# A change to a kernel

A Trainium2 kernel in raw Bass. Each change is traced through the code before it is run; then its result is given, and at the end why.

## The inputs

The reference program's inputs, by name, type and shape:

~~~text
L0_attn_a_x: float32 [2, 1024, 128]
L0_attn_a_W_qk: float32 [128, 2048]
L0_attn_a_W_out: float32 [1024, 128]
L0_attn_b_W_in: float32 [128, 512]
L0_attn_b_b_in: float32 [512]
L0_attn_b_conv_w: float32 [256, 3]
L0_attn_b_conv_b: float32 [256]
L0_attn_b_W_dt: float32 [256, 64]
L0_attn_b_b_dt: float32 [64]
L0_attn_b_W_B: float32 [256, 64]
L0_attn_b_b_B: float32 [64]
L0_attn_b_W_C: float32 [256, 64]
L0_attn_b_b_C: float32 [64]
L0_attn_b_W_si: float32 [64, 256]
L0_attn_b_b_si: float32 [256]
L0_attn_b_D: float32 [256]
L0_attn_b_W_out: float32 [256, 128]
L0_attn_b_b_out: float32 [128]
L0_ffn_gate_w: float32 [128, 16]
L0_ffn_gate_b: float32 [16]
L0_ffn_shared_wg: float32 [128, 64]
L0_ffn_shared_wu: float32 [128, 64]
L0_ffn_shared_wd: float32 [64, 128]
L0_ffn_experts_wg: float32 [16, 128, 64]
L0_ffn_experts_wu: float32 [16, 128, 64]
L0_ffn_experts_wd: float32 [16, 64, 128]
~~~

## The kernel

This version passes the check below. Parts that the changes do not touch are left out, as marked.

~~~python
from contextlib import ExitStack
import concourse.bass as bass
from concourse import mybir
FP32 = mybir.dt.float32
F32R = mybir.dt.float32r
BF16 = mybir.dt.bfloat16
I32 = mybir.dt.int32
ALU = mybir.AluOpType
ACT = mybir.ActivationFunctionType
AX = mybir.AxisListType
P = 128
BATCH, SEQ, D = 2, 1024, 128
TOKENS = BATCH * SEQ
TILES = TOKENS // P
BANK = 512
GROUPS = TOKENS // BANK
PER = BANK // P
EPS = 1e-5
HEADS, DH = 16, 64
PAIRS = HEADS // 2
QT = SEQ // P
BETA = DH ** -0.5
MASKED = -3.0e38
EXPERTS, INTER = 16, 64
STEPS = EXPERTS // 2 + 1
INNER, STATE, TAPS = 256, 64, 3
def wait(eng, sem, value):
    if not isinstance(value, int) or value > 0:
        eng.wait_ge(sem, value)
def bcast(ap, n):
    return ap.unsqueeze(2).to_broadcast([ap.shape[0], ap.shape[1], n])
class Scope:
# ... lines 33 to 39 left out
    def sb(self, name, shape, dt=FP32):
        return self.stack.enter_context(self.nc.sbuf_tensor(f"{self.tag}_{name}", shape, dt))
    def ps(self, name, n=1):
        banks = [self.stack.enter_context(self.nc.psum_tensor(f"{self.tag}_{name}{i}", [P, BANK], FP32))
                 for i in range(n)]
        return banks if n > 1 else banks[0]
    def sem(self, name):
        return self.stack.enter_context(self.nc.semaphore(f"{self.tag}_{name}"))
# ... lines 48 to 60 left out
def layernorm_transposed(nc, s, k, load, banks, xn, sync_first, vector_first, gpsimd_work):
# ... lines 62 to 67 left out
    x_loaded = [s.sem(f"x_loaded{n}") for n in range(GROUPS)]
    small, varied, rooted, normed = s.sem("small"), s.sem("varied"), s.sem("rooted"), s.sem("normed")
    inverted = s.sem("inverted")
    transposed, high, low = s.sem("transposed"), s.sem("high"), s.sem("low")
# ... lines 72 to 83 left out
    def high_part(act, n):
        act.wait_ge(transposed, n + 1)
        act.activation(k.xhi[:, n * BANK:(n + 1) * BANK], tp[n % EARLY][:, :], ACT.Copy).then_inc(high, 1)
    def low_part(dve, n):
        dve.wait_ge(high, n + 1)
        c = slice(n * BANK, (n + 1) * BANK)
        dve.tensor_tensor(k.xlo[:, c], tp[n % EARLY][:, :], k.xhi[:, c].bitcast(FP32), ALU.subtract).then_inc(low, 1)
    with nc.Block() as block:
        @block.sync
        def _(sp):
# ... lines 94 to 96 left out
        def _(pool):
            gpsimd_work(pool)
        @block.vector
        def _(dve):
            count = [0]
            def statistics(n):
                dve.wait_ge(x_loaded[n], 16)
                count[0] = row_statistics(dve, grp(stats, n), grp(moments, n), grp(k.x, n), small, count[0], varied)
            def invert(n):
                dve.wait_ge(rooted, n + 1)
                dve.reciprocal(cols(rstd, n), cols(sd, n)).then_inc(inverted, 1)
            for n in range(EARLY):
                statistics(n)
            for n in range(EARLY):
                invert(n)
                norm(dve, n)
            for n in range(EARLY, GROUPS):
                statistics(n)
            vector_first(dve)
            for n in range(EARLY):
                low_part(dve, n)
            for n in range(EARLY, GROUPS):
                invert(n)
        @block.scalar
        def _(act):
            act.wait_ge(k.ident_made, 2)
            for n in range(GROUPS):
                act.wait_ge(varied, n + 1)
                act.activation(cols(sd, n), grp(moments, n)[:, :, 1], ACT.Sqrt, bias=k.eps[:, :]).then_inc(rooted, 1)
            for n in range(EARLY):
                high_part(act, n)
        @block.tensor
        def _(pe):
            for n in range(EARLY):
                turn(pe, n)
    def later(piece):
        def issue(eng):
            for n in range(EARLY, GROUPS):
                piece(eng, n)
        return issue
    return later(norm), later(turn), later(high_part), later(low_part), low
HALF = QT // 2
UNITS = PAIRS * BATCH
SLOTS = [[(0, 0, 4)], [(1, 1, 4), (3, 3, 4)], [(2, 2, 4), (6, 6, 8)], [(0, 4, 8)], [(1, 4, 8)], [(2, 4, 8)],
         [(3, 4, 8)], [(4, 4, 8)], [(5, 5, 8), (7, 7, 8)]]
NSLOT = len(SLOTS)
MAX_FILLS = [[(0, 0, 1, 0), (1, 0, 2, P)], [(3, 0, 4, 0)], [(2, 0, 3, 0)], [(4, 0, 4, 0)], [(5, 0, 4, 0)],
             [(6, 4, 7, 0)], [(6, 0, 4, 0)], [(7, 0, 4, 0)], [(4, 4, 5, 0), (5, 4, 6, P)], [(7, 4, 8, 0)]]
NMAX = len(MAX_FILLS)
BURSTS = [[(0, 0), (1, 0), (2, 0), (1, 1)], [(3, 0), (2, 1)], [(4, 0)], [(5, 0), (6, 0)], [(7, 0), (8, 0), (8, 1)]]
# ... lines 147 to 152 stand in the diff
NSUM = len(SUM_NEEDS)
HALF_SUMS = [4, NSUM]
SUMMED_AT = [1, 2, 5, 4, 4, 6, 7, 8, 10]
def ring_uses():
    uses = [("K", 0, 0), ("Q", 0, 0), ("T", 0, 0)] + [("M", 0, m) for m in range(NMAX)] + [("K", 1, 0)]
    for unit in range(UNITS):
        more = unit + 1 < UNITS
        for r, row in enumerate(ROUNDS):
            if r == 0 and more:
                uses.append(("T", unit + 1, 0))
            uses += [(what, unit if what == "S" else unit + 1, n) for what, n in row if what == "S" or more]
            if r == 0 and more:
                uses.append(("Q", unit + 1, 0))
            if r == NBURST - 1 and unit + 2 < UNITS:
                uses.append(("K", unit + 2, 0))
    return uses
def attention(nc, k, w_qk, load_x, load_w_out):
    uses = ring_uses()
    number = {use: i for i, use in enumerate(uses)}
    with Scope(nc, "at") as s:
        def two(name, dt=F32R):
            return [s.sb(f"{name}{u}", [P, SEQ], dt) for u in range(2)]
        qh, ql, kh, kl, m_rows = two("qh"), two("ql"), two("kh"), two("kl"), two("m_rows")
        probs = s.sb("probs", [P, 2, NSLOT * BANK])
        sums = k.x[:, :, :].rearrange("p t d -> p (t d)").rearrange("p (l q) -> p l q", l=2)
        k_nat = [s.sb(f"k_nat{u}", [P, QT, P]) for u in range(3)]
        k_t = k.room[:, 0:SEQ]
        w_raw = s.sb("w_raw", [P, 2, P])
        w_hi = [s.sb(f"w_hi{i}", [P, 2, P], F32R) for i in range(2)]
        w_lo = [s.sb(f"w_lo{i}", [P, 2, P], F32R) for i in range(2)]
        inv = [s.sb(f"inv{h}", [P, BANK]) for h in range(2)]
        half_max = s.sb("half_max", [P, 2, QT, 2])
        row_max = s.sb("row_max", [P, 2, DH])
# ... lines 186 to 192 stand in the diff
        consts, cleared = s.sem("consts"), s.sem("cleared")
        w_loaded, w_split = s.sem("w_loaded"), s.sem("w_split")
# ... lines 195 to 200 stand in the diff
        den_ready, ln_done, inv_done, out_used = s.sem("den_ready"), s.sem("ln_done"), s.sem("inv_done"), s.sem("out_used")
        wq_view = w_qk.rearrange("d (a c) -> d a c", a=2)
        def rows(l):
            return slice(DH * l, DH * l + DH)
        def pair(what, unit, n=0):
            return ring[number[(what, unit, n)] % 3]
        def pair_free(pe, what, unit, n=0):
            at = number[(what, unit, n)] - 3
            if at < 0:
                return
            before, u, m = uses[at]
            if before == "S":
                pe.wait_ge(exp_done, NSLOT * u + m + 1)
            if before == "M":
                pe.wait_ge(max_taken, NMAX * u + m + 1)
            if before == "K":
                pe.wait_ge(hi_done, 2 * u + 1)
            if before == "Q":
                pe.wait_ge(q_low, u + 1)
            if before == "T":
                pe.wait_ge(knat_done, u + 1)
        def at_slot(slot, seg=0):
            return slot * BANK + P * sum(b - a for _, a, b in SLOTS[slot][:seg])
        def part(slot, seg, a, b):
            at = at_slot(slot, seg) - P * SLOTS[slot][seg][1]
            return probs[:, :, at + a * P:at + b * P]
        def keys_low(eng, unit):
            eng.wait_ge(hi_done, 2 * unit + 1)
            eng.tensor_tensor(kl[unit % 2][:, :], k_t, kh[unit % 2][:, :].bitcast(FP32), ALU.subtract).then_inc(k_low, 1)
        def load_w(sp, p):
            wait(sp, w_split, 2 * p)
            sp.dma_start(w_raw[:, :, :], wq_view[:, :, p * P:(p + 1) * P]).then_inc(w_loaded, 16)
        def split_w(pool, p):
            pool.wait_ge(w_loaded, 16 * (p + 1))
            wait(pool, proj_ready, 4 * (p - 1))
            pool.tensor_copy(w_hi[p % 2][:, :, :], w_raw[:, :, :]).then_inc(w_split, 1)
            pool.wait_ge(w_split, 2 * p + 1)
            pool.tensor_tensor(w_lo[p % 2][:, :, :], w_raw[:, :, :], w_hi[p % 2][:, :, :].bitcast(FP32),
# ... lines 239 to 257 stand in the diff
            dve.memset(ones_r[:, :].bitcast(FP32), 1.0).then_inc(cleared, 1)
            dve.memset(ones[:, :], 1.0).then_inc(cleared, 1)
            dve.memset(row_max[:, :, :], 0.0).then_inc(cleared, 1)
            dve.memset(half_max[:, :, :, :], MASKED).then_inc(cleared, 1)
        room = k.attn_t[:, 0:TOKENS].rearrange("p (t d) -> p t d", t=TILES)
        norm_rest, turn_rest, high_rest, low_rest, x_low = layernorm_transposed(
            nc, s, k, load_x, [out_ps, misc], room,
            lambda sp: load_w(sp, 0), clear, set_up)
        with nc.Block() as block:
            @block.sync
            def _(sp):
                for p in range(1, PAIRS):
                    load_w(sp, p)
                sp.wait_ge(knat_ps_ready, UNITS)
                sp.wait_ge(k_low, UNITS)
                load_w_out(sp)
            @block.gpsimd
            def _(pool):
                def add_up(unit, n):
                    pool.wait_ge(exp_done, NSLOT * unit + SUM_NEEDS[n] + 1)
                    if unit and n == 0:
                        pool.wait_ge(den_ready, 2 * (2 * unit - 1))
                    if unit and n == HALF_SUMS[0]:
                        pool.wait_ge(den_ready, 2 * (2 * unit))
                    wait(pool, summed, NSUM * unit + n)
                    def add(a, b, left, right):
                        return pool.tensor_tensor(sums[:, :, a * P:b * P], left, right, ALU.add)
                    def more(a, b, slot, seg):
                        return add(a, b, sums[:, :, a * P:b * P], part(slot, seg, a, b))
                    if n == 0:
                        done = add(1, 4, part(0, 0, 1, 4), part(1, 0, 1, 4))
                    elif n == 1:
                        done = pool.tensor_copy(sums[:, :, 0:P], part(0, 0, 0, 1))
                    elif n == 2:
                        done = more(3, 4, 1, 1)
                    elif n == 3:
                        done = more(2, 4, 2, 0)
                    elif n == 4:
                        done = add(4, 8, part(3, 0, 4, 8), part(4, 0, 4, 8))
                    elif n == 5:
                        done = more(6, 8, 2, 1)
                    elif n == 6:
                        done = more(4, 8, 5, 0)
                    elif n == 7:
                        done = more(4, 8, 6, 0)
                    elif n == 8:
                        done = more(4, 8, 7, 0)
                    elif n == 9:
                        done = more(5, 8, 8, 0)
                    else:
                        done = more(7, 8, 8, 1)
                    done.then_inc(summed, 1)
                norm_rest(pool)
                keys_low(pool, 0)
                for unit in range(UNITS):
                    if unit % 2 == 0 and unit // 2 + 1 < PAIRS:
                        split_w(pool, unit // 2 + 1)
                    for n in range(NSUM):
                        add_up(unit, n)
            @block.scalar
            def _(act):
                def keys_high(unit):
                    act.wait_ge(proj_ready, 2 * unit + 1)
                    if unit:
                        act.wait_ge(knat_ps_ready, unit)
                        act.wait_ge(k_low, unit)
                    bank = pair("K", unit)[:, :, :].rearrange("p h c -> p (h c)")
                    act.activation(k_t, bank, ACT.Copy).then_inc(kt_done, 1)
                    act.activation(kh[unit % 2][:, :], bank, ACT.Copy).then_inc(hi_done, 1)
                def queries_high(unit):
                    act.wait_ge(proj_ready, 2 * unit + 2)
                    bank = pair("Q", unit)[:, :, :].rearrange("p h c -> p (h c)")
                    act.activation(qh[unit % 2][:, :], bank, ACT.Copy).then_inc(hi_done, 1)
                def natural_keys(unit):
                    act.wait_ge(knat_ps_ready, unit + 1)
                    for l in range(2):
                        last = act.activation(k_nat[unit % 3][:, :, rows(l)],
                                              pair("T", unit)[:, l, :].rearrange("p (t c) -> p t c", t=QT), ACT.Copy)
                    last.then_inc(knat_done, 1)
                def invert(g, half):
                    n = 2 * g + half
                    act.wait_ge(den_ready, 2 * n + 2)
                    wait(act, out_used, n - 1)
                    act.activation(inv[half][:, :], misc[:, :], ACT.Ln).then_inc(ln_done, 1)
# ... lines 342 to 348 stand in the diff
                    act.activation(probs[:, :, slot * BANK:(slot + 1) * BANK], pair("S", unit, slot)[:, :, :], ACT.Exp,
                                   scale=BETA).then_inc(exp_done, 1)
                act.preload_act_table_set("natural_log_exp_and_others")
                keys_high(0)
                queries_high(0)
                natural_keys(0)
                high_rest(act)
                keys_high(1)
                for unit in range(UNITS):
                    more = unit + 1 < UNITS
                    for r, row in enumerate(ROUNDS):
                        if r == 0 and more:
                            natural_keys(unit + 1)
                        if r == 1 and unit:
                            invert(unit - 1, 1)
                        if r == 3:
                            invert(unit, 0)
                        for what, slot in row:
                            if what == "S":
                                exponentials(unit, slot)
                        if r == 0 and more:
                            queries_high(unit + 1)
                        if r == NBURST - 1 and unit + 2 < UNITS:
                            keys_high(unit + 2)
                invert(UNITS - 1, 1)
            @block.vector
            def _(dve):
                def queries_low(unit):
                    dve.wait_ge(hi_done, 2 * unit + 2)
                    bank = pair("Q", unit)[:, :, :].rearrange("p h c -> p (h c)")
                    dve.tensor_tensor(ql[unit % 2][:, :], bank, qh[unit % 2][:, :].bitcast(FP32), ALU.subtract)\
                       .then_inc(q_low, 1)
                def maxima(unit, m):
                    dve.wait_ge(max_ready, 2 * (NMAX * unit + m) + 2)
                    for i, a, b, at in MAX_FILLS[m]:
                        w, out = (b - a) * P, int(a > 0)
                        if b <= i:
                            last = dve.reduce_max(half_max[:, :, i, out], pair("M", unit, m)[:, :, at:at + w], AX.X)
                            continue
                        for l in range(2):
                            sums_ps = pair("M", unit, m)[:, l, at:at + w]
                            last = dve.tensor_tensor_reduce(
                                out=sums_ps, in0=sums_ps, in1=after_query[:, BANK - w:BANK],
                                scale=1.0, scalar=MASKED, op0=ALU.add, op1=ALU.max,
                                accum_out=half_max[:, l, i, out:out + 1])
                    last.then_inc(max_taken, 1)
                def join_maxima(unit):
# ... lines 396 to 401 stand in the diff
                                      misc[:, 0:P].unsqueeze(1).to_broadcast([P, QT, P]), bcast(neg_pick[:, :], P), ALU.mult)\
                       .then_inc(rows_done, 1)
                def scale_out(g, half):
                    dve.wait_ge(inv_done, 2 * g + half + 1)
                    dve.wait_ge(av_done, 2 * (NBURST * g + (NBURST if half else 1)))
                    at = (g // BATCH) * TOKENS + (g % BATCH) * SEQ + half * BANK
# ... lines 408 to 414 stand in the diff
                    maxima(0, m)
                join_maxima(0)
                keys_low(dve, 1)
                for unit in range(UNITS):
                    more = unit + 1 < UNITS
                    for r, row in enumerate(ROUNDS):
# ... lines 421 to 431 stand in the diff
                            if more:
                                join_maxima(unit + 1)
                            if unit:
                                scale_out(unit - 1, 1)
                            if more:
                                max_rows(unit + 1)
                            if unit + 2 < UNITS:
                                keys_low(dve, unit + 2)
                for half in range(2):
                    scale_out(UNITS - 1, half)
            @block.tensor
            def _(pe):
                def project(unit, what):
                    p, a = unit // 2, int(what == "K")
                    pe.wait_ge(w_split, 2 * p + 2)
                    pair_free(pe, what, unit)
                    for half in range(2):
                        at = (unit % BATCH) * SEQ + half * BANK
                        c, out = slice(at, at + BANK), pair(what, unit)[:, half, :]
                        pe.matmul(out, w_hi[p % 2][:, a, :], k.xhi[:, c], start=True, stop=False)
                        pe.matmul(out, w_hi[p % 2][:, a, :], k.xlo[:, c], start=False, stop=False)
                        last = pe.matmul(out, w_lo[p % 2][:, a, :], k.xhi[:, c], start=False, stop=True)
                    last.then_inc(proj_ready, 1)
                def turn_keys(unit):
                    pe.wait_ge(kt_done, unit + 1)
                    pair_free(pe, "T", unit)
                    for j in range(QT):
                        for l in range(2):
                            last = pe.transpose(pair("T", unit)[:, l, j * DH:(j + 1) * DH], k_t[rows(l), j * P:(j + 1) * P],
                                                k.ident[rows(l), rows(l)])
                    last.then_inc(knat_ps_ready, 1)
                def max_scores(unit, m):
                    u, out = unit % 2, pair("M", unit, m)
                    pe.wait_ge(hi_done, 2 * unit + 2)
                    pair_free(pe, "M", unit, m)
                    for i, a, b, at in MAX_FILLS[m]:
                        for l in range(2):
                            last = pe.matmul(out[:, l, at:at + (b - a) * P], qh[u][rows(l), i * P:(i + 1) * P],
                                             kh[u][rows(l), a * P:b * P], start=True, stop=True)
                            if (i, a, b, at) == MAX_FILLS[m][-1]:
                                last.then_inc(max_ready, 1)
                def turn_max(unit):
                    pe.wait_ge(row_max_done, unit + 1)
                    wait(pe, ln_done, 2 * unit - 1)
                    for l in range(2):
                        pe.matmul(misc[rows(l), 0:P], row_max[:, l, :], k.ident[:, :], start=True, stop=True)\
                          .then_inc(rows_ps_ready, 1)
                def scores(unit, slot):
                    u, out = unit % 2, pair("S", unit, slot)
                    if slot == 0:
                        pe.wait_ge(rows_done, unit + 1)
                        pe.wait_ge(k_low, unit + 1)
                        pe.wait_ge(q_low, unit + 1)
                    pair_free(pe, "S", unit, slot)
                    for seg, (j, a, b) in enumerate(SLOTS[slot]):
                        q, keys, o = slice(a * P, b * P), slice(j * P, (j + 1) * P), at_slot(slot, seg) - slot * BANK
                        to = [out[:, l, o:o + (b - a) * P] for l in range(2)]
                        for l in range(2):
                            pe.matmul(to[l], kh[u][rows(l), keys], qh[u][rows(l), q], start=True, stop=False)
                        for l in range(2):
# ... lines 492 to 500 stand in the diff
                                last.then_inc(scores_ready, 1)
                def outputs(g, r):
                    if r == 0:
                        pe.wait_ge(knat_done, g + 1)
                        wait(pe, out_used, 2 * g)
                    if r == 1:
                        pe.wait_ge(out_used, 2 * g + 1)
                    pe.wait_ge(exp_done, NSLOT * g + max(slot for slot, _ in BURSTS[r]) + 1)
                    for slot, seg in BURSTS[r]:
                        j, a, b = SLOTS[slot][seg]
                        o = (a % HALF) * P
                        for l in range(2):
                            at = at_slot(slot, seg)
                            last = pe.matmul(out_ps[rows(l), o:o + (b - a) * P], k_nat[g % 3][:, j, rows(l)],
                                             probs[:, l, at:at + (b - a) * P], start=(j == 0),
                                             stop=((slot, seg) == BURSTS[r][-1] and r in (0, NBURST - 1)))
                            if (slot, seg) == BURSTS[r][-1]:
                                last.then_inc(av_done, 1)
                def denominators(g, half):
                    pe.wait_ge(summed, NSUM * g + HALF_SUMS[half])
                    if half:
                        pe.wait_ge(rows_done, min(g + 2, UNITS))
                    wait(pe, ln_done, 2 * g + half)
                    for l in range(2):
                        pe.matmul(misc[rows(l), :], ones[:, :], sums[:, l, half * BANK:(half + 1) * BANK],
                                  start=True, stop=True).then_inc(den_ready, 1)
# ... lines 527 to 533 stand in the diff
                        turn_rest(pe)
                    max_scores(0, m)
                pe.wait_ge(x_low, GROUPS)
                project(1, "K")
                for unit in range(UNITS + 1):
                    more = unit + 1 < UNITS
                    for r, row in enumerate(ROUNDS):
                        if r == 0 and unit < UNITS:
                            turn_max(unit)
                        if unit:
                            outputs(unit - 1, r)
                        if r == 1 and unit:
                            denominators(unit - 1, 1)
                        if unit == UNITS:
                            continue
                        if r == 3:
                            denominators(unit, 0)
                        if r == 0 and more:
                            turn_keys(unit + 1)
                        for what, n in row:
                            if what == "S":
                                scores(unit, n)
                            elif more:
                                max_scores(unit + 1, n)
                        if r == 0 and more:
                            project(unit + 1, "Q")
                        if r == NBURST - 1 and unit + 2 < UNITS:
                            project(unit + 2, "K")
RING = 2
BUFS = 3
SPREAD = 4
LAST = STEPS - 1
NSTEPS = STEPS * GROUPS
PREPARE = dict(statistics=-21, root=-17, norm=-14, residual=-13, turn=-12, high=-12,
               low=-12, logits=-10, sigmoid=-9, natural=-8, route1=-8, route2=-8, route3=-7, turn_w=-5, w_high=-5)
FINISH = dict(add_up=0, statistics=2, root=4, norm=5, turn=7, high=7, low=7)
FINISH_FIRST = dict(turn=8, high=8, low=8)
SOURCE_TILES = [[-23, -22.8, -22.6, -22.4], [-20, -19, -18, -13.5], [-13.4, -9, -7.9, -7.8], [-4.9, -4.8, -4.7, -4.6]]
SOURCE_ADDED = [-22, -12.5, -5.5, -1.3]
OWN = {0: dict(norm=-16, residual=-15, turn=-14, high=-13, low=-13, route2=-7, route3=-6),
       1: dict(norm=-5.8, residual=-6, turn=-4.5, high=-4, low=-4)}
ORDER = ["source", "add_up", "sigmoid"] + [p for p in PREPARE if p != "sigmoid"]
def agenda(pieces, with_finish, tiles=False):
    found = []
    for n in range(GROUPS):
        for piece in pieces:
            if piece == "source":
                found += [(at, piece, n, t) for t, at in enumerate(SOURCE_TILES[n])] if tiles else \
                    [(SOURCE_ADDED[n], piece, n, 0)]
            if piece in PREPARE:
                at = PREPARE[piece] + STEPS * n
                if piece == "root" and n == 1:
                    at = PREPARE["sigmoid"]
                at = OWN.get(n, {}).get(piece, at)
                found.append((at, piece, n, "prepare"))
            if piece in FINISH and (with_finish and n + 1 < GROUPS or piece == "add_up"):
                at = FINISH_FIRST.get(piece, FINISH[piece]) if n == 0 else FINISH[piece]
                found.append((at + STEPS * (n + 1), piece, n, "finish"))
    return sorted(found, key=lambda f: (f[0], ORDER.index(f[1])))
class GroupNorm:
    def __init__(self, s, tag):
        self.xn = s.sb(f"{tag}_xn", [P, PER, D])
        self.stats, self.moments = s.sb(f"{tag}_stats", [P, PER, 6]), s.sb(f"{tag}_moments", [P, PER, 2])
        self.sd, self.rstd = [s.sb(f"{tag}_{n}", [P, PER]) for n in ("sd", "rstd")]
        self.small, self.varied, self.rooted, self.normed, self.turned, self.high, self.low = [
            s.sem(f"{tag}_{n}") for n in ("small", "varied", "rooted", "normed", "turned", "high", "low")]
# ... lines 600 to 621 left out
def mixture(nc, tag, k, f, source, source_ready=None, load_x=None, weights=None, next_norm=False, store=None, ahead_of=None, first=None):
    with Scope(nc, tag) as s:
        g_ps, u_ps, acc, misc = s.ps("g", RING), s.ps("u", RING), s.ps("acc"), s.ps("misc", 2)
        src_ps = [g_ps[0], g_ps[1], u_ps[0], u_ps[1]]
        gate = [s.sb(f"gate{r}", [P, BANK]) for r in range(BUFS)]
        prod = [s.sb(f"prod{r}", [P, BANK]) for r in range(BUFS)]
        hid = [s.sb(f"hid{r}", [P, BANK]) for r in range(BUFS)]
        wb = [s.sb(f"wb{r}", [P, BANK]) for r in range(SPREAD)]
        wb_loaded = [s.sem(f"wb_loaded{r}") for r in range(SPREAD)]
        g_ready, u_ready = s.sem("g_ready"), s.sem("u_ready")
        gated, weighted = s.sem("gated"), s.sem("weighted")
        hid_ready, down_done, acc_used, stored = s.sem("hid_ready"), s.sem("down_done"), s.sem("acc_used"), s.sem("stored")
        x_loaded = [s.sem(f"x_loaded{n}") for n in range(GROUPS if load_x else 0)]
        sourced, added, summed = s.sem("sourced"), s.sem("added"), s.sem("summed")
        before, after = first or GroupNorm(s, "before"), GroupNorm(s, "after") if next_norm else None
        early = 1 if first else 0
        score_t = s.sb("score_t", [EXPERTS, BANK])
# ... lines 639 to 644 left out
        logit_ready, scored, nat_ready, nat_read = [s.sem(n) for n in ("logit_ready", "scored", "nat_ready", "nat_read")]
        route_step, w_ready, wt_ready, wt_done, wt_stored = [
            s.sem(n) for n in ("route_step", "w_ready", "wt_ready", "wt_done", "wt_stored")]
        wt_far = nc.dram_tensor(f"{tag}_wt_far", [2, EXPERTS, BANK], FP32)
        if weights:
# ... lines 650 to 652 left out
            loaded, split, padded, low_split, iota_made = [
                s.sem(n) for n in ("loaded", "split", "padded", "low_split", "iota_made")]
        def grp(t, n):
            return t[:, n * PER:(n + 1) * PER, :]
        def cols(n):
            return slice(n * BANK, (n + 1) * BANK)
        def interleave(pieces, emit, step, tiles=False):
            todo = [item for item in agenda(pieces, next_norm, tiles)
# ... lines 661 to 671 left out
        with nc.Block() as block:
            @block.tensor
            def _(pe):
# ... lines 675 to 753 left out
                interleave(("source", "turn", "logits", "natural", "turn_w"), emit, step, tiles=True)
            @block.scalar
            def _(act):
# ... lines 757 to 791 left out
            def _(dve):
# ... lines 793 to 810 left out
                def emit(piece, n, kind):
                    norm = before if kind == "prepare" else after
                    if piece == "source":
# ... lines 814 to 816 left out
                        dve.tensor_tensor(grp(k.x, n), grp(k.x, n),
                                          src_ps[n][:, :].rearrange("p (t d) -> p t d", t=PER), ALU.add)\
# ... lines 819 to 837 left out
                    elif piece == "route1":
# ... lines 839 to 848 left out
                        dve.tensor_tensor(den[:, :], top[:, :, 0], top[:, :, 1], ALU.add)
# ... lines 850 to 852 left out
                    elif piece == "route2":
                        dve.tensor_copy(at_f[:, :, :], at_top[:, :, 0:2].rearrange("p t r -> p r t"))
                        then(dve.reciprocal(rec[:, :], den[:, :]))
                        dve.tensor_tensor(share[:, :, :], top[:, :, 0:2].rearrange("p t r -> p r t"),
                                          rec[:, :].unsqueeze(1).to_broadcast([P, 2, PER]), ALU.mult)
                        then(dve.tensor_tensor(picked[:, :, :, :], f.iota[:, :, :].unsqueeze(1).to_broadcast([P, 2, PER, EXPERTS]),
                                               at_f[:, :, :].unsqueeze(3).to_broadcast([P, 2, PER, EXPERTS]), ALU.is_equal))
                    elif piece == "route3":
                        then(dve.tensor_tensor(parts[:, :, :, :], picked[:, :, :, :],
                                               share[:, :, :].unsqueeze(3).to_broadcast([P, 2, PER, EXPERTS]), ALU.mult))
                        wait(dve, wt_ready, n)
                        dve.tensor_tensor(w[:, :, :], parts[:, 0, :, :], parts[:, 1, :, :], ALU.add).then_inc(w_ready, 1)
                        if weights and n == 0:
                            for i, (lo, hi, src) in enumerate(((f.wg_lo, f.wg_hi, raw["wg"]), (f.wu_lo, f.wu_hi, raw["wu"]))):
# ... lines 867 to 869 left out
                    elif piece == "add_up":
                        dve.wait_ge(down_done, STEPS * (n + 1))
                        dve.wait_ge(summed, n + 1)
                        dve.tensor_tensor(grp(k.x, n), grp(k.xr, n),
                                          acc[:, :].rearrange("p (t d) -> p t d", t=PER), ALU.add).then_inc(acc_used, 1)
# ... lines 875 to 877 left out
            def _(pool):
                if weights:
# ... lines 880 to 884 left out
                    pool.iota(iota_i[:, :, :], pattern=[[0, PER], [1, EXPERTS]], base=0, channel_multiplier=0)\
# ... lines 886 to 897 left out
                def emit(piece, n, kind):
# ... lines 899 to 902 left out
                    pool.tensor_tensor(grp(k.xr, n), grp(k.x, n), before.xn[:, :, :], ALU.add).then_inc(summed, 1)
                interleave(("residual",), emit, step)
            if True:
                @block.sync
                def _(sp):
# ... lines 908 to 943 left out
class StateSpaceWeights:
    def __init__(self, s, ins):
        KT = INNER // P
        self.ins, self.loaded, self.w_in_loaded = ins, s.sem("ssm_loaded"), s.sem("ssm_w_in_loaded")
        self.scaled, self.split = s.sem("ssm_scaled"), s.sem("ssm_split")
# ... lines 949 to 1002 left out
SSM_BANKS = 4
def state_space(nc, k, v, z, source, first):
    KT = INNER // P
    LATE = GROUPS - 1
    with Scope(nc, "ss") as s:
# ... lines 1008 to 1013 left out
        sg = [room(TOKENS) for _ in range(KT)]
        xs = [room(TOKENS) for _ in range(KT)]
        sig = [room(BANK) for _ in range(2)]
        dt_t, decay, drive, state, y = [s.sb(n, [P, SEQ]) for n in ("dt_t", "decay", "drive", "state", "y")]
        rows = PER * BATCH
        y_c = s.sb("y_c", [P, 2, rows, STATE])
        yt = s.sb("yt", [P, SEQ])
        stats, moments = s.sb("stats", [P, 2, rows, 6]), s.sb("moments", [P, 2, rows, 2])
        sd, rstd = [s.sb(n, [P, 2, rows]) for n in ("sd", "rstd")]
        late = GroupNorm(s, "late")
        main_ready, main_sig, xs_done = s.sem("main_ready"), s.sem("main_sig"), s.sem("xs_done")
        gate_ready, gate_done = s.sem("gate_ready"), s.sem("gate_done")
        link, edged, summed_up = s.sem("link"), s.sem("edged"), s.sem("summed_up")
        ssm_ready, dt_done, skipped = s.sem("ssm_ready"), s.sem("dt_done"), s.sem("skipped")
        y_done, nat_ready = s.sem("y_done"), s.sem("nat_ready")
        varied, rooted, normed, yt_ready, yt_done = [
            s.sem(n) for n in ("varied", "rooted", "normed", "yt_ready", "yt_done")]
        out_ready, closed = s.sem("out_ready"), s.sem("closed")
        first_z, sourced, biased, added = s.sem("first_z"), s.sem("sourced"), s.sem("biased"), s.sem("added")
        number = {use: i for i, use in enumerate(SSM_USES)}
        def bank(what, i):
            if (what, i) not in number:
                return st_ps[1 + i - SETS]
            return ring[number[(what, i)] % SSM_BANKS]
        def bank_free(pe, what, i):
            if (what, i) not in number:
                pe.wait_ge(y_done, 2)
                return
            at = number[(what, i)] - SSM_BANKS
            if at >= 0:
                before, j = SSM_USES[at]
# ... lines 1045 to 1051 left out
        def tokens(b, h):
            return slice(b * SEQ + h * BANK, b * SEQ + (h + 1) * BANK)
        def half(h):
            return slice(h * BANK, (h + 1) * BANK)
        first_x = k.x[:, 0:PER, :]
        last_x = k.x[:, LATE * PER:(LATE + 1) * PER, :]
        last_cols = slice(LATE * BANK, (LATE + 1) * BANK)
        with nc.Block() as block:
            @block.gpsimd
            def _(pool):
                pool.wait_ge(v.loaded, v.count)
                pool.wait_ge(late.normed, 1)
                each = b_out[:, :].unsqueeze(1).to_broadcast([P, TILES, D])
                pool.tensor_tensor(k.x[:, :, :], k.x[:, :, :], each, ALU.add).then_inc(biased, 1)
                for i in range(2 * SETS):
                    h, b, c = tile(i)
                    pool.wait_ge(xs_done, i + 1)
                    pool.tensor_scalar(z[c][:, tokens(b, h)], xs[c][:, tokens(b, h)], v.skip[:, c:c + 1],
                                       b_si[:, c:c + 1], ALU.mult, ALU.add).then_inc(skipped, 1)
# ... lines 1071 to 1076 left out
            def _(pe):
                def main(i):
# ... lines 1079 to 1083 left out
                    for t in reversed(range(TAPS)):
                        back = TAPS - 1 - t
                        skip = 2 if h == 0 and back else 0
                        at = b * SEQ + h * BANK
                        o, r = out[:, skip:BANK], slice(at + skip - back, at + BANK - back)
# ... lines 1089 to 1109 left out
                def states(h):
                    if h:
                        pe.wait_ge(y_done, h)
                    for q, name in enumerate(("dt", "B", "C")):
# ... lines 1114 to 1120 left out
                def turn_y(h):
# ... lines 1122 to 1126 left out
                    for t in range(PER):
                        at = (h * PER + t) * P
                        last = pe.transpose(turn_ps[:, t * P:(t + 1) * P], y[:, at:at + P], k.ident[:, :])
# ... lines 1130 to 1174 left out
            def _(act):
                def use_main(i):
                    _, _, c = tile(i)
# ... lines 1178 to 1229 left out
            def _(dve):
# ... lines 1231 to 1235 left out
                def edges():
                    taps = v.tap_row[0:2, :, :]
                    dve.scalar_tensor_tensor(out=v.edge[:, :], in0=taps[:, :, 1], scalar=k.ident[0:2, 0:1],
                                             in1=taps[:, :, 0], op0=ALU.mult, op1=ALU.add).then_inc(edged, 1)
# ... lines 1240 to 1242 left out
                def biases():
                    w = v.conv_w
                    dve.tensor_tensor(v.bias[:, :], w[:, :, 0], w[:, :, 1], ALU.add).then_inc(summed_up, 1)
                    dve.wait_ge(summed_up, 1)
                    dve.tensor_tensor(v.bias[:, :], v.bias[:, :], w[:, :, 2], ALU.add).then_inc(summed_up, 1)
# ... lines 1248 to 1250 left out
                    dve.tensor_tensor(v.bias[:, :], v.bias[:, :], v.conv_b[:, :], ALU.add).then_inc(summed_up, 1)
                    dve.wait_ge(summed_up, 4)
                def silu(i):
                    h, b, c = tile(i)
                    dve.wait_ge(main_sig, i + 1)
                    dve.scalar_tensor_tensor(out=xs[c][:, tokens(b, h)], in0=bank("main", i)[:, :], scalar=v.bias[:, c:c + 1],
                                             in1=sig[i % 2], op0=ALU.add, op1=ALU.mult).then_inc(xs_done, 1)
                def scan(h):
                    r = half(h)
                    dve.wait_ge(dt_done, h + 1)
                    dve.tensor_scalar(decay[:, r], dt_t[:, r], -1.0, 1.0, ALU.mult, ALU.add)
                    dve.wait_ge(ssm_ready, 3 * h + 2)
                    then(dve.scalar_tensor_tensor(out=drive[:, r], in0=st_ps[1][:, :], scalar=b_s["B"][:, :],
                                                  in1=dt_t[:, r], op0=ALU.add, op1=ALU.mult))
                    first = 0.0 if h == 0 else state[:, BANK - 1:BANK]
                    then(dve.tensor_tensor_scan(state[:, r], decay[:, r], drive[:, r], first, ALU.mult, ALU.add))
                    dve.wait_ge(ssm_ready, 3 * h + 3)
                    dve.scalar_tensor_tensor(out=y[:, r], in0=st_ps[2][:, :], scalar=b_s["C"][:, :],
                                             in1=state[:, r], op0=ALU.add, op1=ALU.mult).then_inc(y_done, 1)
# ... lines 1270 to 1280 left out
                def add_out(i):
# ... lines 1282 to 1285 left out
                    dve.tensor_tensor(z[c][:, r], z[c][:, r], bank("out", i)[:, :], ALU.add).then_inc(closed, 1)
# ... lines 1287 to 1318 left out
                dve.tensor_tensor(first_x, first_x, st_ps[0][:, :].rearrange("p (t d) -> p t d", t=PER), ALU.add)\
# ... lines 1320 to 1329 left out
def hybrid_block_kernel(nc, ins, out):
# ... lines 1331 to 1334 left out
    with Scope(nc, "all") as s:
# ... lines 1336 to 1341 left out
        k.ident_made = ident_made = s.sem("ident_made")
        with nc.Block() as block:
            @block.gpsimd
            def _(pool):
# ... lines 1346 to 1348 left out
                pool.affine_select(out=k.ident[:, :], in_=k.ident[:, :], compare_op=ALU.not_equal, fill=1.0,
                                   base=0, pattern=[[-1, P]], channel_multiplier=1)
# ... lines 1351 to 1354 left out
        with Scope(nc, "a1") as a1:
            k.attn_t = a1.sb("attn_t", [P, PAIRS * BATCH * SEQ])
            k.room = a1.sb("room", [P, PAIRS * D])
            w_out_loaded = a1.sem("w_out_loaded")
# ... lines 1359 to 1364 left out
def rest(nc, k, r, ins, pick, load_x, w_out_loaded, out_view):
# ... lines 1366 to 1374 left out
    f.wt = r.sb("wt", [EXPERTS, BANK])
# ... lines 1376 to 1411 left out
~~~

## The check

Each version is built for the chip and then run in the instruction-level simulator with its race detector on. The run must end, and the outputs must be finite and agree with the reference within bounds. A version can fail by a data race, a semaphore race, a deadlock, NaN or inf, wrong values, a read of memory that it has not written, or a refusal by the build. The simulator fills memory that was never written with NaN and refuses most reads of bytes that still belong to an earlier tile. The race detector takes semaphore waits and drains, with what follows from them, as order. Queue order serves between TensorE's matmuls and transposes, except in the row-tile case below; on another engine it does not order a compute instruction's write after an earlier compute instruction's read, whatever the distance. It also counts as data races, when nothing orders them, two engines on one PSUM bank and 32-partition quadrant, reads included; two matmuls from different row tiles of one tiling mode into one bank and quadrant; and two Pool instructions in which different Q7 cores both read or both write the same 16 partitions, the cores being counted from each operand's start partition. A wait on an engine's compute instruction covers its earlier compute instructions. Most reads of SBUF or PSUM bytes last written under another tensor's name are refused, padding included.

## Change 1, to the kernel above

~~~diff
--- before.py
+++ after.py
@@ -147,6 +147,7 @@
 NBURST = len(BURSTS)
 ROUNDS = [[("S", 0)], [("S", 1), ("M", 0), ("S", 2), ("M", 1)], [("S", 3), ("M", 2), ("S", 4), ("M", 3), ("M", 4)],
           [("S", 5), ("M", 5), ("S", 6), ("M", 6), ("M", 7)], [("M", 8), ("S", 7), ("M", 9), ("S", 8)]]
+DIAGONAL = [slot for slot in range(NSLOT) if any(a == j for j, a, _ in SLOTS[slot])]
 FIRST_OF_HALF = {0: 0, 1: 1}
 BURST_OF = [max(r for r, b in enumerate(BURSTS) if any(s == slot for s, _ in b)) for slot in range(NSLOT)]
 SUM_NEEDS = [1, 0, 1, 2, 4, 2, 5, 6, 7, 8, 8]
@@ -186,7 +187,7 @@
         neg_pick = s.sb("neg_pick", [P, QT])
         ones_r = s.sb("ones_r", [P, P], F32R)
         ones = s.sb("ones", [P, DH])
-        eye2, mask2 = s.sb("eye2", [P, 2, P], BF16), s.sb("mask2", [P, 2, P], BF16)
+        late_key = s.sb("late_key", [P, P])
         after_query = s.sb("after_query", [P, BANK])
         ring = [s.stack.enter_context(nc.psum_tensor(f"at_ring{i}", [P, 2, BANK], FP32)) for i in range(3)]
         out_ps, misc = s.ps("out"), s.ps("misc")
@@ -195,6 +196,7 @@
         proj_ready, hi_done, kt_done = s.sem("proj_ready"), s.sem("hi_done"), s.sem("kt_done")
         k_low, q_low = s.sem("k_low"), s.sem("q_low")
         knat_ps_ready, knat_done = s.sem("knat_ps_ready"), s.sem("knat_done")
+        masked = s.sem("masked")
         max_ready, max_taken, row_max_done = s.sem("max_ready"), s.sem("max_taken"), s.sem("row_max_done")
         rows_ps_ready, rows_done = s.sem("rows_ps_ready"), s.sem("rows_done")
         scores_ready, exp_done, av_done, summed = s.sem("scores_ready"), s.sem("exp_done"), s.sem("av_done"), s.sem("summed_up")
@@ -239,19 +241,16 @@
                                ALU.subtract).then_inc(w_split, 1)
         def set_up(pool):
             split_w(pool, 0)
-            pool.memset(eye2[:, :, :], 0.0).then_inc(consts, 1)
-            pool.memset(mask2[:, :, :], 0.0).then_inc(consts, 1)
+            pool.memset(late_key[:, :], 0.0).then_inc(consts, 1)
             pool.memset(neg_pick[:, :], 0.0).then_inc(consts, 1)
             pool.memset(after_query[:, :], 0.0).then_inc(consts, 1)
-            pool.wait_ge(consts, 4)
+            pool.wait_ge(consts, 3)
             pool.affine_select(out=after_query[:, BANK - P:BANK], in_=after_query[:, BANK - P:BANK], compare_op=ALU.is_ge,
                                fill=MASKED, base=0, pattern=[[-1, P]], channel_multiplier=1).then_inc(consts, 1)
+            pool.affine_select(out=late_key[:, :], in_=late_key[:, :], compare_op=ALU.is_ge, fill=MASKED,
+                               base=0, pattern=[[1, P]], channel_multiplier=-1).then_inc(consts, 1)
             pool.wait_ge(consts, 5)
             for l in range(2):
-                pool.affine_select(out=eye2[rows(l), :, :], in_=eye2[rows(l), :, :], compare_op=ALU.not_equal, fill=1.0,
-                                   base=0, pattern=[[DH, 2], [-1, P]], channel_multiplier=1).then_inc(consts, 1)
-                pool.affine_select(out=mask2[rows(l), :, :], in_=mask2[rows(l), :, :], compare_op=ALU.is_ge, fill=MASKED,
-                                   base=0, pattern=[[DH, 2], [-1, P]], channel_multiplier=1).then_inc(consts, 1)
                 pool.affine_select(out=neg_pick[rows(l), :], in_=neg_pick[rows(l), :], compare_op=ALU.not_equal, fill=-1.0,
                                    base=0, pattern=[[-1, QT]], channel_multiplier=1).then_inc(consts, 1)
         def clear(dve):
@@ -342,7 +341,10 @@
                     act.wait_ge(ln_done, n + 1)
                     act.activation(inv[half][:, :], inv[half][:, :], ACT.Exp, scale=-1.0).then_inc(inv_done, 1)
                 def exponentials(unit, slot):
-                    act.wait_ge(scores_ready, 2 * (NSLOT * unit + slot) + 2)
+                    if slot in DIAGONAL:
+                        act.wait_ge(masked, len(DIAGONAL) * unit + DIAGONAL.index(slot) + 1)
+                    else:
+                        act.wait_ge(scores_ready, 2 * (NSLOT * unit + slot) + 2)
                     if unit:
                         act.wait_ge(av_done, 2 * (NBURST * (unit - 1) + BURST_OF[slot]) + 2)
                         act.wait_ge(summed, NSUM * (unit - 1) + SUMMED_AT[slot] + 1)
@@ -396,6 +398,13 @@
                     dve.wait_ge(max_taken, NMAX * (unit + 1))
                     wait(dve, rows_ps_ready, 2 * unit)
                     dve.reduce_max(row_max[:, :, 0:QT], half_max[:, :, :, :], AX.X).then_inc(row_max_done, 1)
+                def mask_scores(unit, slot):
+                    dve.wait_ge(scores_ready, 2 * (NSLOT * unit + slot) + 2)
+                    at = [(at_slot(slot, seg) - slot * BANK) // P for seg, (j, a, _) in enumerate(SLOTS[slot]) if a == j]
+                    tiles = pair("S", unit, slot)[:, :, :].rearrange("p l (s c) -> p l s c", c=P)
+                    own = tiles[:, :, 0:at[-1] + 1:max(at[-1], 1), :]
+                    dve.tensor_tensor(own, own, late_key[:, :].unsqueeze(1).unsqueeze(1).to_broadcast([P, 2, len(at), P]),
+                                      ALU.add).then_inc(masked, 1)
                 def max_rows(unit):
                     dve.wait_ge(rows_ps_ready, 2 * unit + 2)
                     dve.tensor_tensor(m_rows[unit % 2][:, :].rearrange("r (i q) -> r i q", i=QT),
@@ -408,7 +417,7 @@
                     dve.tensor_tensor(k.attn_t[:, at:at + BANK], out_ps[:, :], inv[half][:, :], ALU.mult)\
                        .then_inc(out_used, 1)
                 queries_low(0)
-                dve.wait_ge(consts, 11)
+                dve.wait_ge(consts, 7)
                 for m in range(NMAX):
                     if m == NMAX // 2:
                         low_rest(dve)
@@ -421,11 +430,14 @@
                         if r == 0:
                             if unit == 0:
                                 max_rows(0)
+                            mask_scores(unit, 0)
                             if unit:
                                 scale_out(unit - 1, 0)
                             if more:
                                 queries_low(unit + 1)
                         for what, m in row:
+                            if what == "S" and m in DIAGONAL and r:
+                                mask_scores(unit, m)
                             if what == "M" and more:
                                 maxima(unit + 1, m)
                         if r == NBURST - 1:
@@ -492,9 +504,6 @@
                             pe.matmul(to[l], kh[u][rows(l), keys], ql[u][rows(l), q], start=False, stop=False)
                         for l in range(2):
                             pe.matmul(to[l], kl[u][rows(l), keys], qh[u][rows(l), q], start=False, stop=False)
-                        for h in range(2 if a == j else 0):
-                            for l in range(2):
-                                pe.matmul(to[l][:, 0:P], mask2[rows(l), h, :], eye2[rows(l), h, :], start=False, stop=False)
                         for l in range(2):
                             last = pe.matmul(to[l], ones_r[rows(l), :], m_rows[u][rows(l), q], start=False, stop=True)
                             if seg + 1 == len(SLOTS[slot]):
@@ -527,7 +536,7 @@
                 project(0, "K")
                 project(0, "Q")
                 turn_keys(0)
-                pe.wait_ge(consts, 11)
+                pe.wait_ge(consts, 7)
                 pe.wait_ge(cleared, 4)
                 for m in range(NMAX):
                     if m == NMAX // 2:
~~~

### Trace

1. The diff, hunk by hunk.
 - `DIAGONAL` is new: the slots with a segment where `a == j`.
 - `eye2` and `mask2` (BF16) go. `late_key`, fp32 [P, P], comes.
 - A new semaphore `masked`.
 - `set_up`: three memsets, wait 3, two `affine_select`, wait 5, then the two `neg_pick` selects.
 - `exponentials`: diagonal slots wait on `masked`, the others still on `scores_ready`.
 - `mask_scores` is new: a vector in-place add on the ring's "S" banks.
 - The vector and tensor `consts` waits go from 11 to 7.
 - Vector loop: mask of slot 0 at r == 0, of the other diagonal slots inside the row loop.
 - `scores` loses its mask matmuls.

2. Does `consts` add up? Memsets of `late_key`, `neg_pick` and `after_query` give 3, and `pool.wait_ge(consts, 3)` has exactly those before it. The two selects give 5, and `wait_ge(consts, 5)` follows. The two `neg_pick` selects give 7. Vector and tensor both wait for 7, the final total, and only gpsimd increments. The `neg_pick` selects write disjoint partitions, 0-63 and 64-127, and their memset lies behind a wait. The count is exact.

3. Is `late_key` the right way round? The score matmul has `kh[...keys]` stationary and `qh[...q]` moving, so partitions are keys and columns queries. The select keeps 0 where `-p + q >= 0` and fills `MASKED` where key > query. The removed `mask2` filled where `p + 64h - c < 0`, with partition as query and column as key: the same set. It is memset over all of [P, P] before the select, so every byte is written under this name. Its 512 bytes per partition replace 1024.

4. Which slots and tiles?
 - Slot 0, (0,0,4): at = [0].
 - Slot 1, (1,1,4),(3,3,4): widths 3 and 1, at = [0, 3].
 - Slot 2, (2,2,4),(6,6,8): at = [0, 2].
 - Slots 3 to 6 have j = 0, 1, 2, 3 with a = 4: none.
 - Slot 7, (4,4,8): [0].
 - Slot 8, (5,5,8),(7,7,8): [0, 3].
 So `DIAGONAL` is [0, 1, 2, 7, 8]. The slices are 0:1:1, 0:4:3 and 0:3:2, selecting 1, 2 and 2 tiles, equal to `len(at)`. Each tile is the first 128 queries of its segment, the same columns as the old `to[l][:, 0:P]`.

5. Is the operand legal? `own` is [P, 2, n, 128] in PSUM, fp32, steps 512, up to 384, and 1; `late_key` is broadcast with steps 0, 0, 1. Three free dimensions are already written in `route2`'s `dve.tensor_tensor(picked...`. Only one tensor input is from PSUM, within the one-input limit the Trainium skill's PSUM page states, and the write is 4-byte. The step of 512 elements crosses into the next bank; the Trainium skill's SBUF page has VectorE PSUM reads and writes with such a 2 KiB step landing in the next bank of the same partition. Both operands start at partition 0. Output and in0 are identical patterns, so the update is plain in place.

6. Can values overflow? The bank holds score minus row maximum; adding -3.0e38 stays above -3.4e38 for any ordinary score, and `ACT.Exp` at scale 0.125 sees about -3.75e37 and gives 0. The old version added the same constant in PSUM. The final matmul with `ones_r` still carries `stop=True`, and the add comes after it, so the accumulation bits play no part.

7. Is the bank safe from collision? `mask_scores` waits for `2 * (NSLOT * unit + slot) + 2`, both last matmuls of that slot. ACT waits `masked` at `5 * unit + index + 1`; vector issues slots 0, 1, 2, 7, 8 in that order, so unit 0 gives 1 to 5, unit 7 gives 36 to 40, and unit 15 ends at 80. ACT's order after PE follows through vector's wait. PE reuses the pair after `exp_done`, which follows `masked`. Other PE and ACT work meanwhile is in other ring pairs, `out_ps` or `misc`.

8. Does the vector write follow every earlier vector read of the same pair? A previous "M" tenant was read by `maxima`, which increments `max_taken`; PE waited on it in `pair_free`, then wrote and incremented `scores_ready`, on which the mask waits. A "Q" tenant goes through `q_low`; an "S" tenant through `exp_done`. Older tenants follow by the chain, so the order rests on waits rather than on the queue.

9. Does moving vector into the exponential path close a cycle? Unit 0: `max_rows(0)` needs PE's `turn_max(0)`; PE then does `turn_keys(1)` and `scores(0, 0)`. The ring uses run K1, T1, S0, Q1, so S0 reuses M9, taken before the loop. `mask_scores(0, 0)` then runs, ACT exponentiates and calls `queries_high(1)`, and `queries_low(1)` follows. No wait points backwards.

10. Middle unit u, r = 0: the mask stands before `scale_out(u-1, 0)`. Does `scores(u, 0)` need that scale-out? PE before it does `turn_max(u)`, `outputs(u-1, 0)` with `out_used >= 2(u-1)` (set by `scale_out(u-2, 1)`, one unit earlier on vector), and `turn_keys`. The wait `out_used >= 2(u-1) + 1` comes only in `outputs(u-1, 1)`, after `scores(u, 0)`. S0's ring place was S8 of u-1, whose mask came in the previous r = 4. Thus the inserted wait cannot be the one that blocks.

11. r = 1: PE order is S1, M0, S2, M1; vector order is mask 1, maxima 0, mask 2, maxima 1. S1 reuses T, freed by `knat_done`; M0 reuses S0 (masked earlier); S2 reuses Q (`q_low` issued at r = 0); M1 reuses S1. r = 4: M8, S7, M9, S8 on both engines; S7 reuses M6, M9 reuses M7, S8 reuses M8. `project(u+2, "K")` reuses S7, needing mask 7, which vector issues before `join_maxima` and `max_rows(u+1)`. `denominators(u, 0)` at r = 3 needs exponentials up to slot 2, masked in r = 1. These all run forward.

12. Last unit, 15: no "M", "T", "Q" or "K" uses; S slots follow one another and each reuse needs the exponential three back, masked already where diagonal. The final `scale_out` calls follow all masks. PE's extra pass waits on `exp_done` only as before.

13. What went with the removed matmuls? No increment or wait. They were neither first nor last of an accumulation, and the remaining l = 0, 1 alternation keeps each row tile in its own bank. Left-out lines decide nothing here.

14. Weighing: no fault was found in counts, geometry, operands or ordering. The riskiest new access is the vector in-place add on the ring pair between PE and ACT; it is closed by `dve.wait_ge(scores_ready, ...+ 2)` before it and `act.wait_ge(masked, ...)` after it. Some doubt remains over how the builder treats the stepped slice. The forecast is a pass.

Verdict before the run: it passes the check (chance of passing: 93 in 100).

### Result

The version passed the check. It also gave the right result on a Trainium2 chip.

## Why change 1 passed

A near version deadlocked:

~~~text
DeadlockException: Deadlock detected!
simulate(): machine quiescent with 30 timeline(s) still parked — deadlock:
  core 0 I-1764: parked on SemWait { wait: SyncWait { sync_type: semaphore, id: 107, ant_name: Some("at_hi_done"), wait_mode: sem_ge_imm, wait_value: Some(4), wait_reg: None }, receive_overhead_ns: 7 }
  core 0 I-220: parked on SemWait { wait: SyncWait { sync_type: semaphore, id: 105, ant_name: Some("at_w_split"), wait_mode: sem_ge_imm, wait_value: Some(6), wait_reg: None }, receive_overhead_ns: 0 }
[cut]
~~~

From that version to this one:

~~~diff
--- before.py
+++ after.py
@@ -431,4 +431,5 @@
                             if unit == 0:
                                 max_rows(0)
+                            mask_scores(unit, 0)
                             if unit:
                                 scale_out(unit - 1, 0)
@@ -436,5 +437,5 @@
                                 queries_low(unit + 1)
                         for what, m in row:
-                            if what == "S" and m in DIAGONAL:
+                            if what == "S" and m in DIAGONAL and r:
                                 mask_scores(unit, m)
                             if what == "M" and more:
~~~

The riskiest place is the order of vector work at `r == 0`. ACT now runs `exponentials(unit, 0)`, which waits on `masked`, before `queries_high(unit + 1)`. Vector's `queries_low(unit + 1)` waits for the `hi_done` increment which that call gives.

The version holds because `mask_scores(unit, 0)` stands before `queries_low(unit + 1)`, and `and r` keeps the row loop from masking slot 0 a second time.

In the near version slot 0 was masked only in the row loop, after `queries_low(unit + 1)`. In unit 0, `keys_high(0)`, `queries_high(0)` and `keys_high(1)` bring `hi_done` to 3. `queries_low(1)` waits for 4, which only `queries_high(1)` gives; that call stands behind ACT's wait `masked >= 1`, and the mask stands behind `queries_low(1)`. The message shows I-1764 parked on `at_hi_done` at 4. It names no engine: likely this vector wait, though `max_scores(1, 0)` on the tensor engine waits for the same value. The `at_w_split` wait for 6 is likely `load_w(sp, 3)`, a consequence.

The deciding rule comes from the code: two in-order streams must not each wait for what the other issues later.

The trace in hindsight. The forecast was right. Step 9 decided it: mask, then exponentials and `queries_high(1)`, then `queries_low(1)`. It gives the order that holds, without showing that the opposite order blocks; step 10 adds that the mask needs no scale-out of the same round.

Step 12 is false in "each reuse needs the exponential three back": in unit 15, slot 1 takes the place of M9 of unit 15, the uses running M9, S8, S0, S1, so `pair_free` waits for `max_taken` at 160. That wait is also met, since vector takes those maxima in unit 14.

The result settles step 14's doubt over the stepped slice: it built, passed and gave the right result on the chip.

To carry over. When work is put between a producer and a consumer on another engine, list what the consumer issues afterwards and check that the new work stands before any wait for that on its own in-order engine.
